# A change to a kernel

A Trainium2 kernel in raw Bass for eight cores. Each change is traced through the code before it is run; then its result is given, and at the end why.

## The inputs

From the reference program:

~~~python
kernel_name = 'mk_recurrent_d1_jaxref_1024_5a69b7'
def setup_inputs(seed: int = 0):
    np.random.seed(seed)
    _w = jnp.asarray
    def _L0_attn_setup():
        import jax, jax.numpy as jnp
        import numpy as np
        N_EMBD = 1024
        N_HEAD = 16
        HEAD_DIM = N_EMBD // N_HEAD
        LATENT_DIM = N_EMBD // 2
        B, T = (4, 2048)
        key = jax.random.key(seed)
        ks = jax.random.split(key, 5)
        def init(k, fan_in, fan_out):
            bound = 1.0 / np.sqrt(fan_in)
            return jax.random.uniform(k, (fan_in, fan_out), jnp.float32, -bound, bound)
        return {'x': jax.random.normal(ks[0], (B, T, N_EMBD), jnp.float32), 'Wc_down': init(ks[1], N_EMBD, LATENT_DIM), 'Wq_up': init(ks[2], LATENT_DIM, N_EMBD), 'Wkv_up': init(ks[3], LATENT_DIM, 2 * HEAD_DIM), 'Wc_proj': init(ks[4], N_EMBD, N_EMBD)}
    _L0_attn_in = _L0_attn_setup()
    def _L0_ffn_setup():
        import jax, jax.numpy as jnp
        import numpy as np
        DIM = 1024
        HIDDEN = 3072
        SCALE = 1.0 / 127.0
        def _dequant(w_int, dtype):
            return w_int.astype(dtype) * jnp.asarray(SCALE, dtype)
        key = jax.random.key(seed)
        k_x, k_g, k_u, k_d = jax.random.split(key, 4)
        x = jax.random.normal(k_x, (4, 2048, DIM), dtype=jnp.float32)
        w_gate = jax.random.randint(k_g, (HIDDEN, DIM), -127, 128, dtype=jnp.int32)
        w_up = jax.random.randint(k_u, (HIDDEN, DIM), -127, 128, dtype=jnp.int32)
        w_down = jax.random.randint(k_d, (DIM, HIDDEN), -127, 128, dtype=jnp.int32)
        return {'x': x, 'w_gate': w_gate, 'w_up': w_up, 'w_down': w_down}
    _L0_ffn_in = _L0_ffn_setup()
    _d = {
        "L0_attn_x": _L0_attn_in["x"],
        "L0_attn_Wc_down": _L0_attn_in["Wc_down"],
        "L0_attn_Wq_up": _L0_attn_in["Wq_up"],
        "L0_attn_Wkv_up": _L0_attn_in["Wkv_up"],
        "L0_attn_Wc_proj": _L0_attn_in["Wc_proj"],
        "L0_ffn_w_gate": _L0_ffn_in["w_gate"],
        "L0_ffn_w_up": _L0_ffn_in["w_up"],
        "L0_ffn_w_down": _L0_ffn_in["w_down"],
    }
    _x0 = _d["L0_attn_x"]
    _d["L0_attn_x"] = jax.random.normal(jax.random.fold_in(jax.random.key(seed), 1), (2, 8192, 1024), dtype=_x0.dtype)
    del _x0
    return _d
~~~

## The kernel

This version passes the check below. Parts that the changes do not touch are left out, as marked.

~~~python
from collections import deque
from contextlib import ExitStack
import numpy as np
import ml_dtypes
import concourse.bass as bass
import concourse.mybir as mybir
from concourse.bass_utils import run_bass_kernel_spmd
F32 = mybir.dt.float32
BF16 = mybir.dt.bfloat16
I32 = mybir.dt.int32
AF = mybir.ActivationFunctionType
ALU = mybir.AluOpType
# ... lines 13 to 16 left out
T = 8192
D = 1024
NH = 16
HD = 64
LAT = 512
FH = 3072
NG = T // 512
DK = D // 128
LK = LAT // 128
FM = FH // 128
# ... lines 27 to 29 left out
NBLK = NG // 4
XR = 4
WR = 3
DR = 9
PR = 7
NPASS = 4
LB = NG - 4
# ... lines 37 to 45 stand in the diff
    def __init__(self, sem, n, t):
        self.sem = sem
        self.n = n
        self.t = t
def x_place(j):
# ... lines 51 to 53 left out
class Plan:
    RATE = {"sync": 250.0, "gpsimd": 170.0}
    LATE = {"tensor": 150.0, "vector": 110.0, "scalar": 200.0, "gpsimd": 150.0, "sync": 0.0}
    def __init__(self):
        self.order = {k: [] for k in ("tensor", "vector", "scalar", "gpsimd", "sync")}
        self.count = {}
        self.at = {}
        self.freed = {}
        self.bank = {}
        self.buf = {}
# ... lines 64 to 70 stand in the diff
        t = self.T[engine]
        for ev in after:
# ... lines 73 to 80 stand in the diff
            t = self.expect(engine, c + (self.LATE[engine] if i else 0.0), after)
        if step is not None:
            self.order[engine].append(step)
        ev = None
        if sem is not None:
            n = self.count[sem] = self.count.get(sem, 0) + by
            ev = Event(sem, n, t + self.LATE[engine])
            self.at[name or step] = ev
        return ev
    def load(self, engine, step, kb, sem, after=()):
# ... lines 91 to 93 left out
        n = self.count[sem] = self.count.get(sem, 0) + 16
        ev = self.at[step] = Event(sem, n, self.dma_t[engine] + 4500.0)
        return ev
def make_plan():
    p = Plan()
    def now():
        return p.T["tensor"]
    def ready(*evs):
        t = 0.0
        for k in evs:
            if k is None:
# ... lines 105 to 111 stand in the diff
    h_free = []
    wd_free = [None] * DR
    x_tok = {}
    x_free = {}
# ... lines 116 to 127 left out
    t_mk = p.load("sync", ("mask",), 64, "mask")
# ... lines 129 to 131 left out
    t_cst = p.step("gpsimd", ("const",), 2100.0, sem="const")
    p.step("scalar", ("table",), 1300.0)
    free_banks = {4: [], 5: [], 7: []}
    def bank_t():
        if not free_banks:
            return INF
        return min(ready(*f) for f in free_banks.values())
    def take(job):
        b = min(free_banks, key=lambda k: ready(*free_banks[k]))
        fr = free_banks.pop(b)
        p.bank[job] = b
        p.freed[job] = fr
        return b, fr
    def give(b, evs):
        free_banks[b] = evs
    teff_tok = []
    def gen_teff():
# ... lines 149 to 157 left out
        for hf in range(2):
# ... lines 159 to 161 left out
            eng, c = ("scalar", 400.0) if hf == 0 else ("vector", 430.0)
# ... lines 163 to 209 left out
    k_tok = {}
    v_tok = {}
    kmx_tok = {}
    q_tok = {}
    bias_tok = {}
# ... lines 215 to 217 left out
    qT_free = [None, None]
    bnd_free = [None, None]
    q_done = set()
    slot_done = set()
    def gen_group(g):
        evs = []
        for jj in range(4):
# ... lines 225 to 234 left out
        yield lambda: 0.0 if g < 4 or g - 2 in q_done else INF
        par = g % 2
        oc = p.step("gpsimd", ("own", g), 1300.0, evs + (own_free[par] if g >= 4 else []), "own")
        own_tok[g] = oc
        if g >= 4:
# ... lines 240 to 253 stand in the diff
        xnT_free[0] = [mm, oc]
        yield lambda: max(ready(ksq), bank_t())
        b, fr = take(("ksum", g))
        mm = pe(("ksum", g), mm_cost(512), [ksq, t_cst] + fr, f"fill{b}")
# ... lines 258 to 264 left out
        b, fr = take(("lat", e))
# ... lines 266 to 276 left out
        for half in range(2):
# ... lines 278 to 287 left out
        q_tok[e] = qe
        sq = p.step("gpsimd", ("sq", e), 2200.0, [qe, sq_free[0]], "sq")
        red = None
        for half in range(2):
# ... lines 292 to 298 left out
        b, fr = take(("turn", e))
# ... lines 300 to 307 left out
        bias_tok[e] = a
        bnd_free[par] = a
    gu_tok = {}
    gu_free = [None] * WR
    wd_tok = {}
# ... lines 313 to 327 left out
    def load_wd(n):
        if n < 24 * NBLK:
            c, s = n % 24, n % DR
            p.before["wd", n] = [wd_free[s], wdb_tok[c] if n >= 24 else None, wd_wb[s]]
            wd_tok[n] = p.load("gpsimd" if n < 24 else "sync", ("wd", n), 512 if n < 24 else 256,
                               f"{'fd' if n < 24 else 'sd'}{s}", p.before["wd", n])
            wd_wb[s] = None
    def keep_wd(n):
        if n < 24:
            s = n % DR
            wdb_tok[n] = wd_wb[s] = p.load("sync", ("wd_out", n), 256, f"wb{s}", [wd_tok[n]])
    own_f_tok = {0: None}
# ... lines 340 to 343 left out
    acc_free = [None] * 4
    acc_open = [False] * 4
# ... lines 346 to 350 left out
    si_free = [None, None]
    fetched = set()
    ends = deque()
    held = [False, False]
# ... lines 355 to 360 stand in the diff
                               [own_spill[4 * b + tt], own_f_free[0]]) for tt in range(4)]
    def own_ready(b):
        if b == 0:
            return ready(*[own_tok.get(g) for g in range(4)])
        if b not in own_f_tok:
            if all(4 * b + tt in own_spill for tt in range(4)):
                load_own(b)
# ... lines 368 to 415 stand in the diff
            gu_free[s] = mm
            load_gu(n + WR)
            if n >= FM - DR and n < FM:
                load_wd(n - FM + DR)
        own_f_free[0] = mm
# ... lines 421 to 465 stand in the diff
            fetch(4 * b + tt, nh)
        steps = [(i, tt) for i in range(8) for tt in range(4)] + [(i, tt) for tt in range(4) for i in range(8, 12)]
        for i, tt in steps:
            n = n0 + i
# ... lines 470 to 474 left out
            bd, fr = bs[tt]
            job = ("sum", b, nh, tt)
            p.before[job] = (h_tok[0], None)
            sem = f"fill{bd}" if i == 11 else "wd_used" if tt == 3 else None
            mm = pe(job + (i,), 2 * mm_cost(512), ([wd_tok[n]] if tt == 0 else []) + ([h_tok[0]] + fr if i == 0 else []),
                    sem, name=job if i == 11 else ("wd_used", n))
# ... lines 481 to 490 left out
    def four_t():
        ts = sorted(ready(*f) for f in free_banks.values())
        return ts[3] if len(ts) > 3 else INF
    def fetch(e, nh):
        q = e % 2
        if e < LB and (e, nh) in s_spill and (e, nh) not in fetched and not held[q]:
            held[q] = True
            fetched.add((e, nh))
            p.before["s_in", e, nh] = si_free[q]
            si_tok[q] = p.load("sync", ("s_in", e, nh), 128, f"si{q}", [s_spill[(e, nh)], si_free[q]])
            p.before["xo", e, nh] = xo_free[q]
            xo_tok[q] = p.load("sync", ("xo", e, nh), 256, f"xo{q}", [xo_free[q]])
    def end_ready(e, nh, tt, half):
        if half == 0 and acc_open[tt]:
            return INF
        if half == 1:
            fetch(e, nh)
            if e < LB and (e, nh) not in fetched or LB <= e < NG - 2 and (e, nh) not in s_spill:
                return INF
        return 0.0
    def down_end(e, nh, tt, acc, bd=None):
# ... lines 512 to 538 left out
        acc_free[tt] = u1
# ... lines 540 to 542 left out
        if direct:
            p.before["u2", e, nh] = t_part
            u2 = p.step("vector", ("u2", e, nh), 690.0, [u1, t_part], "u2")
            over = nu == NU
            last = over and e >= LB and nh == 1
# ... lines 548 to 558 left out
        acc_open[tt] = False
        if tt < 2:
            fetch(e + 2, nh)
    units = p.units
    for e in range(NG):
        for hg in range(NPASS):
            order = [("full", t) for t in range(0, 4 * e, 2)] + [("dA", 4 * e), ("dB", 4 * e + 2)]
            if e == NG - 1 and hg == NPASS - 1:
                order = order[-2:] + order[:-2]
            for i, (kind, t) in enumerate(order):
                units.append((e, hg, kind, t, i == 0, i == len(order) - 1))
    NU = len(units)
# ... lines 571 to 579 left out
    p_tok = {}
    bufs = deque([(0, [t_cst]), (1, [t_cst])])
    av_free = [None]
    def p_prior(u):
        w = p.before["slot", u]
        return (True, None) if w is None else (w in av_tok, av_tok.get(w))
    def unit_t(u):
        e, hg, kind, t, first, last = units[u]
# ... lines 588 to 619 stand in the diff
            return INF
        return max(ready(p_tok.get(u), v_tok.get(t // 4)), ready(*av_free) if first and u else 0.0)
    def emit_av(u):
        e, hg, kind, t, first, last = units[u]
        mm = pe(("av", u), 8 * 30.0, [p_tok[u], v_tok[t // 4]] + (av_free if first else []), "av")
        av_tok[u] = mm
        if last:
            emit_norm(e, hg, mm)
# ... lines 628 to 641 left out
        b, fr = take(("yT", e, r))
        mm = pe(("yT", e, r), 4 * 56.0, [yt, t_id] + fr, f"fill{b}")
        y_free[r] = mm
        epi_done.add((e, r))
        ev = p.step("vector", ("yT", e, r), 430.0, [mm, yT_free[par]], f"read{b}", name=("yT_sb", e, r))
# ... lines 647 to 654 left out
        mm = None
        for nh in range(2):
# ... lines 657 to 687 left out
        def step(self):
            try:
                self.at = next(self.gen)
            except StopIteration:
                self.done = True
# ... lines 693 to 698 left out
    def ffn():
        for b in range(NBLK):
            yield from gen_gu(b)
            for nh in range(2):
                yield from (gen_down_alone(b, nh) if nu == NU else gen_down(b, nh))
    urgent = deque()
    background = deque()
# ... lines 706 to 712 stand in the diff
        yield lambda: ready(x_tok.get(12))
        load_gu(1)
        load_gu(2)
        t_wp[0] = p.load("gpsimd", ("wproj",), 4096, "wproj")
        yield lambda: ready(xn_tok.get(T // 128 - 1))
# ... lines 718 to 720 left out
    work = [Work(queries()), Work(gen_teff()), Work(groups())]
    lazy = Work(ffn())
    bg = [Work(ln_all()), Work(later())]
    def pump():
# ... lines 725 to 727 left out
        while moved:
            moved = False
            for w in list(bg):
                if w.done:
                    bg.remove(w)
                elif p.T["vector"] <= now() + (400.0 if len(xn_tok) >= 4 * PRO else 3000.0) and w.at() <= now() + 400.0:
# ... lines 734 to 812 stand in the diff
    def __init__(self, eng):
        self.eng = eng
        self.met = {}
    def wait_ge(self, sem, n):
        if self.met.get(id(sem), 0) < n:
            self.met[id(sem)] = n
            self.eng.wait_ge(sem, n)
def build_program():
# ... lines 821 to 827 left out
    wgu_d = nc.dram_tensor("wgu", [FM, 128, 2 * D], I32, kind="ExternalInput")
    wd_d = nc.dram_tensor("wd", [24, 128, 1024], I32, kind="ExternalInput")
# ... lines 830 to 843 left out
    teffk = sbuf("teffk", [128, DK, 128], BF16)
    teffv = sbuf("teffv", [128, DK, HD], BF16)
# ... lines 846 to 853 left out
    xnT = sbuf("xnT", [128, DK, 512], BF16)
    own_st = sbuf("own_st", [128, 2, DK, 128], BF16)
    own_f = sbuf("own_f", [128, 4, DK, 128], BF16)
# ... lines 857 to 865 left out
    h_sb = sbuf("h_sb", [128, FM, 512], BF16)
    wgu = sbuf("wgu_sb", [128, WR, 2, DK, 128], BF16)
    wdr = sbuf("wdr", [128, DR, 2, 512], BF16)
# ... lines 869 to 892 left out
    ps = es.enter_context(nc.psum_tensor("ps", [128, 4096], F32))
    def bank(b):
        return ps[:, b * 512:(b + 1) * 512]
# ... lines 896 to 903 left out
    units = p.units
    S = {name: es.enter_context(nc.semaphore(name)) for name in p.count}
    ident = ident_sb[:, 0:128]
    def point(ev):
        return S[ev.sem], ev.n
    def at(*step):
        return point(p.at[step])
# ... lines 911 to 915 left out
    def tensor_program(eng):
        pe = Queue(eng)
        def free(job):
            for ev in p.freed[job]:
                pe.wait_ge(*point(ev))
        for step in p.order["tensor"]:
            kind = step[0]
            if kind == "score":
                u = step[1]
                e, hg, unit, t, first, last = units[u]
                par, sb = e % 2, p.buf[u]
# ... lines 927 to 938 left out
                mm.then_inc(S["score"])
            elif kind == "av":
                u = step[1]
                e, hg, unit, t, first, last = units[u]
# ... lines 943 to 945 left out
                if first and u:
                    pe.wait_ge(*(at("y", e, hg - 1) if hg else at("y", e - 1, NPASS - 1)))
                for i in range(8):
                    tt, o, m = i // 4, i // 2 % 2, i % 2
                    c = AVB * 512 + (2 * m + o) * 65
                    blk = (o * 2 + tt) * 2 + m
# ... lines 952 to 957 stand in the diff
                if k2 == 0:
                    if kind == "gate":
                        pe.wait_ge(*at("gu", n))
                        for tt in range(4):
                            blk = n // FM
                            pe.wait_ge(*(at("own_in", 4 * blk + tt) if blk else at("own", tt)))
                    free((kind, n))
                for k in (2 * k2, 2 * k2 + 1):
# ... lines 966 to 988 stand in the diff
                n = (blk * 2 + nh) * 12 + i
                b = p.bank[job]
                if tt == 0:
                    pe.wait_ge(*at("wd", n))
                if i == 0:
                    pe.wait_ge(*at("h", blk * FM + FM - 1))
# ... lines 995 to 999 left out
                if i == 11:
                    mm.then_inc(S[f"fill{b}"])
                elif tt == 3:
                    mm.then_inc(S["wd_used"])
            elif kind == "xT":
                j = step[1]
                b = p.bank[step]
                pe.wait_ge(*at("xn", j))
                pe.wait_ge(*at("ident"))
                free(step)
                for c in range(DK):
# ... lines 1011 to 1034 stand in the diff
                pe.wait_ge(*at("const"))
                free(step)
                mm = eng.matmul(bank(b), ones_sb[:, :], ksq_sb[:, :], start=True, stop=True)
                mm.then_inc(S[f"fill{b}"])
            elif kind == "lat":
                e, m = step[1:]
                b = p.bank["lat", e]
                if m == 0:
                    pe.wait_ge(*at("own", e))
# ... lines 1044 to 1048 left out
                if m == LK - 1:
                    mm.then_inc(S[f"fill{b}"])
            elif kind == "q":
                e, half, m2 = step[1:]
# ... lines 1053 to 1062 left out
                if m2 == 1:
                    mm.then_inc(S[f"fill{b}"])
            elif kind == "qsum":
                e, half = step[1:]
# ... lines 1067 to 1072 left out
                mm.then_inc(S[f"fill{b}"])
# ... lines 1074 to 1142 left out
        for step in p.order["scalar"]:
# ... lines 1144 to 1214 left out
        for step in p.order["vector"]:
# ... lines 1216 to 1256 left out
                v.tensor_copy(kT[:, g * 512:(g + 1) * 512], bank(p.bank["K", g])).then_inc(S[f"read{p.bank['K', g]}"])
# ... lines 1258 to 1332 left out
                v.tensor_tensor(pv, pv, mk, ALU.mult).then_inc(S["cut_v"])
# ... lines 1334 to 1394 left out
                v.scalar_tensor_tensor(gv, t_sb[:, :], 1.0, gv, ALU.add, ALU.mult).then_inc(S["h1"])
# ... lines 1396 to 1445 left out
    def gpsimd_program(g_eng):
# ... lines 1447 to 1449 left out
        for step in p.order["gpsimd"]:
# ... lines 1451 to 1536 left out
                g_eng.tensor_tensor(pv, pv, mk, ALU.mult).then_inc(S["cut_g"])
# ... lines 1538 to 1551 left out
            elif kind == "wd":
# ... lines 1553 to 1556 left out
                g_eng.dma_start(wdr[:, n % DR, :, :].rearrange("p a c -> p (a c)"),
                                wd_d[n, :, :]).then_inc(S[f"fd{n % DR}"], 16)
            elif kind == "out":
                e, nh, sem = step[1:]
                pool.wait_ge(*at("res", e, nh))
                g_eng.dma_start(out_d[e * 128:(e + 1) * 128, half_row(nh)], acc_sb[:, e % 4, :]).then_inc(S[sem], 16)
# ... lines 1563 to 1576 left out
    def sync_program(s_eng):
        sp = Queue(s_eng)
        for step in p.order["sync"]:
            kind = step[0]
            if kind == "x":
                j = step[1]
                if p.before["x", j] is not None:
                    sp.wait_ge(*point(p.before["x", j]))
                s_eng.dma_start(x_tile(j), xb_d[j * 128:(j + 1) * 128, :]).then_inc(S[f"x{x_place(j)}"], 16)
            elif kind == "xo_last":
                q = step[1]
                sp.wait_ge(*point(p.before["xo_last", q]))
# ... lines 1589 to 1595 left out
            elif kind == "own_out":
                g = step[1]
                sp.wait_ge(*at("own", g))
                s_eng.dma_start(own_d[g, :, :],
                                own_tile(g).rearrange("p k n -> p (k n)")).then_inc(S[f"os{g % 2}"], 16)
# ... lines 1601 to 1607 stand in the diff
                n = step[1]
                for ev in p.before["gu", n]:
                    if ev is not None:
                        sp.wait_ge(*point(ev))
                s_eng.dma_start(wgu[:, n % WR, :, :, :].rearrange("p a k c -> p (a k c)"),
                                wgub_d[n % FM, :, :]).then_inc(S[f"sg{n % WR}"], 16)
            elif kind == "gu_out":
                n = step[1]
                sp.wait_ge(*at("gu", n))
                s_eng.dma_start(wgub_d[n, :, :],
                                wgu[:, n % WR, :, :, :].rearrange("p a k c -> p (a k c)")).then_inc(S[f"gub{n % WR}"], 16)
            elif kind == "wd":
                n = step[1]
                for ev in p.before["wd", n]:
                    if ev is not None:
                        sp.wait_ge(*point(ev))
                s_eng.dma_start(wdr[:, n % DR, :, :].rearrange("p a c -> p (a c)"),
                                wdb_d[n % 24, :, :]).then_inc(S[f"sd{n % DR}"], 16)
            elif kind == "wd_out":
                n = step[1]
                sp.wait_ge(*at("wd", n))
                s_eng.dma_start(wdb_d[n, :, :],
                                wdr[:, n % DR, :, :].rearrange("p a c -> p (a c)")).then_inc(S[f"wb{n % DR}"], 16)
            elif kind == "s_out":
                e, nh = step[1:]
                sp.wait_ge(*at("s", e, nh))
                s_eng.dma_start(s_d[e, :, half_row(nh)], s_st[:, nh, :]).then_inc(S[f"sp{nh}"], 16)
            elif kind == "s_in":
                e, nh = step[1:]
                sp.wait_ge(*at("s_out", e, nh))
                if p.before[step] is not None:
                    sp.wait_ge(*point(p.before[step]))
                s_eng.dma_start(s_in[:, e % 2, :], s_d[e, :, half_row(nh)]).then_inc(S[f"si{e % 2}"], 16)
            elif kind == "xo":
                e, nh = step[1:]
                if p.before[step] is not None:
                    sp.wait_ge(*point(p.before[step]))
                s_eng.dma_start(xo_t[:, e % 2, :], xo_d[e * 128:(e + 1) * 128, half_row(nh)]).then_inc(S[f"xo{e % 2}"], 16)
            elif kind == "out":
                e, nh, sem = step[1:]
                sp.wait_ge(*at("res", e, nh))
                s_eng.dma_start(out_d[e * 128:(e + 1) * 128, half_row(nh)], acc_sb[:, e % 4, :]).then_inc(S[sem], 16)
# ... lines 1650 to 1656 left out
    for u, (e, hg, unit, t, first, last) in enumerate(units):
# ... lines 1658 to 1674 left out
    key = (4 * np.arange(32)[None, :] + np.asarray(cls)[:, None]).reshape(128, 1)
    qry = (4 * np.arange(32) + i)[None, :]
    m32 = (key <= qry).astype(np.float32)
    one = np.concatenate([m32, np.ones((128, 32), np.float32)], axis=1)
    two = np.concatenate([np.zeros((128, 32), np.float32), m32], axis=1)
# ... lines 1680 to 1685 left out
    wgu = np.stack([chunks(wg), chunks(wu)], axis=2).reshape(FM, 128, 2 * D)
# ... lines 1687 to 1714 left out
~~~

## The check

Each version is built for the chip and then run in the instruction-level simulator with its race detector on. The run must end, and the outputs must be finite and agree with the reference within bounds. A version can fail by a data race, a semaphore race, a deadlock, NaN or inf, wrong values, a read of memory that it has not written, or a refusal by the build. The simulator fills memory that was never written with NaN and refuses most reads of bytes that still belong to an earlier tile.

## Change 1, to the kernel above

~~~diff
--- before.py
+++ after.py
@@ -37,9 +37,9 @@
 PRO = 4
 SCALE3 = 0.25 * SIG ** 3
 INF = 1e18
-PE_WORK = 1191e3
-SPARE = 40e3
-KEEP = 5
+KEEP = 4
+SWITCH = 95.0
+MARGIN = 350.0
 AVB = 6
 class Event:
     __slots__ = ("sem", "n", "t")
@@ -64,7 +64,7 @@
         self.slot = {}
         self.before = {}
         self.units = []
-        self.pe_work = 0.0
+        self.mode = "full"
         self.T = {k: 0.0 for k in self.order}
         self.dma_t = {"sync": 0.0, "gpsimd": 0.0}
     def expect(self, engine, cost, after=()):
@@ -73,8 +73,6 @@
             if ev is not None:
                 t = max(t, ev.t)
         self.T[engine] = t + cost
-        if engine == "tensor":
-            self.pe_work += cost
         return t + cost
     def step(self, engine, step, cost=0.0, after=(), sem=None, by=1, name=None):
         for i, c in enumerate(cost if isinstance(cost, list) else [cost]):
@@ -105,7 +103,10 @@
                 return INF
             t = max(t, k.t)
         return t
-    def pe(step, cost, after=(), sem=None, name=None):
+    def pe(step, cost, after=(), sem=None, name=None, mode="full"):
+        if mode != p.mode:
+            p.T["tensor"] += SWITCH
+            p.mode = mode
         return p.step("tensor", step, cost, after, sem, 1, name)
     def mm_cost(cols):
         return max(29.0, cols / 2.4 + 2)
@@ -240,14 +241,22 @@
             own_spill[g] = p.load("sync", ("own_out", g), 256, f"os{par}", [oc])
         yield lambda: max(ready(*teff_tok, *evs) if len(teff_tok) == 2 else INF, bank_t())
         b, fr = take(("K", g))
-        mm = pe(("K", g), DK * mm_cost(512), evs + teff_tok + fr, f"fill{b}")
+        for k2 in range(DK // 2):
+            mm = pe(("K", g, k2), 2 * mm_cost(512), evs + teff_tok + fr if k2 == 0 else [],
+                    f"fill{b}" if k2 == DK // 2 - 1 else None, name=("K", g))
+            if k2 < DK // 2 - 1:
+                yield lambda: 0.0
         kev = p.step("vector", ("K", g), 690.0, [mm], f"read{b}", name=("kT", g))
         give(b, [kev])
         k_tok[g] = kev
         ksq = p.step("gpsimd", ("ksq", g), 1100.0, [kev, ksq_free[0]], "ksq")
         yield lambda: bank_t()
         b, fr = take(("V", g))
-        mm = pe(("V", g), 4 * DK * mm_cost(64), fr, f"fill{b}")
+        for jj in range(4):
+            mm = pe(("V", g, jj), DK * mm_cost(64), fr if jj == 0 else [], f"fill{b}" if jj == 3 else None,
+                    name=("V", g))
+            if jj < 3:
+                yield lambda: 0.0
         vev = p.step("vector", ("V", g), 430.0, [mm, t_cst], f"read{b}", name=("v", g))
         give(b, [vev])
         v_tok[g] = vev
@@ -355,6 +364,7 @@
     kept = {}
     h_tok = [None]
     own_f_free = [None]
+    lazy_mode = ["half"]
     def load_own(b):
         p.before["own_f", b] = own_f_free[0]
         own_f_tok[b] = [p.load("sync", ("own_in", 4 * b + tt), 256, f"ow{tt}",
@@ -368,48 +378,68 @@
             else:
                 return INF
         return ready(*own_f_tok[b])
+    def two_t():
+        ts = sorted(ready(*f) for f in free_banks.values())
+        return ts[1] if len(ts) > 1 else INF
+    def parted(job):
+        return p.at[("phase",) + job].t + 250.0
     def gen_gu(b):
         for m in range(FM):
             n = b * FM + m
             s = n % WR
             gr = m % 2
+            alone = nu == NU
+            lazy_mode[0] = "full" if alone else "half"
             if m == 0:
-                yield lambda: max(own_ready(b), ready(gu_tok.get(n)), bank_t())
+                yield lambda: max(own_ready(b), ready(gu_tok.get(n)), bank_t() if alone else two_t())
                 if b == 0:
                     own_f_tok[0] = [own_tok[g] for g in range(4)]
             else:
-                yield lambda: max(ready(gu_tok.get(n)), bank_t())
+                yield lambda: max(ready(gu_tok.get(n)), bank_t() if alone else two_t())
             keep_gu(n)
-            bg, fr = take(("gate", n))
-            for k2 in range(DK // 2):
-                mm = pe(("gate", n, k2), 2 * mm_cost(512), [gu_tok[n]] + own_f_tok[b] + fr if k2 == 0 else [],
-                        f"fill{bg}" if k2 == DK // 2 - 1 else None, name=("gate", n))
-                if k2 < DK // 2 - 1:
-                    yield lambda: 0.0
-            alone = nu == NU
             p.before["h1", n] = g_free[gr]
             p.before["tanh", n] = t_free[0]
+            bg, fr = take(("gate", n))
             if alone:
+                for k2 in range(DK // 2):
+                    mm = pe(("gate", n, k2), 2 * mm_cost(512), [gu_tok[n]] + own_f_tok[b] + fr if k2 == 0 else [],
+                            f"fill{bg}" if k2 == DK // 2 - 1 else None, name=("gate", n))
+                    if k2 < DK // 2 - 1:
+                        yield lambda: 0.0
                 th = p.step("scalar", ("tanh_p", n), 480.0, [mm, t_free[0]], "tanh", name=("tanh", n))
                 h1 = p.step("vector", ("h1_p", n), 690.0, [th, g_free[gr]], f"read{bg}", name=("h1", n))
                 give(bg, [h1])
                 t_free[0] = h1
+                yield lambda: bank_t()
+                bu, fr = take(("up", n))
+                for k2 in range(DK // 2):
+                    mm = pe(("up", n, k2), 2 * mm_cost(512), fr if k2 == 0 else [],
+                            f"fill{bu}" if k2 == DK // 2 - 1 else None, name=("up", n))
+                    if k2 < DK // 2 - 1:
+                        yield lambda: 0.0
+                up = mm
             else:
+                bu, fr2 = take(("up", n))
+                for ph in range(2):
+                    if ph:
+                        yield lambda: parted(("gu2", n))
+                    for k2 in range(DK // 2):
+                        end = ph and k2 == DK // 2 - 1
+                        up = pe(("gu2", n, ph, k2), 2 * mm_cost(512),
+                                [gu_tok[n]] + own_f_tok[b] + fr + fr2 if ph + k2 == 0 else [],
+                                f"fill{bu}" if end else "phase" if k2 == DK // 2 - 1 else None,
+                                name=("up", n) if end else ("phase", "gu2", n), mode="half")
+                        if end:
+                            mm = p.step("tensor", None, 4.0, [], f"fill{bg}", name=("gate", n))
+                        elif k2 < DK // 2 - 1:
+                            yield lambda: 0.0
                 gc = p.step("vector", ("gate", n), 690.0, [mm, g_free[gr]], f"read{bg}", name=("gate_sb", n))
                 give(bg, [gc])
                 th = p.step("scalar", ("tanh", n), 480.0, [gc, t_free[0]], "tanh", name=("tanh", n))
-            yield lambda: bank_t()
-            bu, fr = take(("up", n))
-            for k2 in range(DK // 2):
-                mm = pe(("up", n, k2), 2 * mm_cost(512), fr if k2 == 0 else [],
-                        f"fill{bu}" if k2 == DK // 2 - 1 else None, name=("up", n))
-                if k2 < DK // 2 - 1:
-                    yield lambda: 0.0
-            if not alone:
                 h1 = p.step("vector", ("h1", n), 690.0, [th], "h1")
                 t_free[0] = h1
             p.before["h2", n] = list(h_free)
-            h2 = p.step("vector", ("h2", n), 690.0, [h1, mm] + h_free, f"read{bu}", name=("h", n))
+            h2 = p.step("vector", ("h2", n), 690.0, [h1, up] + h_free, f"read{bu}", name=("h", n))
             g_free[gr] = h2
             give(bu, [h2])
             h_tok[0] = h2
@@ -421,45 +451,63 @@
         if b + 1 < NBLK:
             own_ready(b + 1)
     def gen_down(b, nh):
-        mm = None
         n0 = (b * 2 + nh) * 12
         accd = [None] * 4
+        lazy_mode[0] = "half"
         for half in range(2):
-            for tt in range(4):
-                e = 4 * b + tt
-                job = ("down", b, nh, half, tt)
-                yield lambda: max(ready(wd_tok.get(n0 + 6 * half), h_tok[0]), bank_t(), end_ready(e, nh, tt, half))
-                bd, fr = take(job)
-                if half == 0:
-                    acc_open[tt] = True
-                    if tt >= 2:
-                        fetch(e - 2, nh)
-                for i2 in range(6):
-                    n = n0 + 6 * half + i2
-                    if i2 > 0:
-                        yield lambda: ready(wd_tok.get(n))
-                    if tt == 0:
-                        keep_wd(n)
-                        if b + 1 < NBLK:
-                            own_ready(b + 1)
-                    sem = f"fill{bd}" if i2 == 5 else "wd_used" if tt == 3 else None
-                    mm = pe(job + (i2,), 2 * mm_cost(512), [wd_tok[n]] + ([h_tok[0]] + fr if i2 == 0 else []),
-                            sem, name=job if i2 == 5 else ("wd_used", n))
-                    if tt == 3:
-                        wd_free[n % DR] = mm
-                        load_wd(n + DR)
-                p.before[job] = (h_tok[0], acc_free[tt])
-                accd[tt] = p.step("vector", job, 690.0, [mm, acc_free[tt] if half == 0 else accd[tt]],
-                                  f"read{bd}", name=("acc", b, nh, half, tt))
-                if half == 1:
-                    background.append(down_end(e, nh, tt, accd[tt]))
-                give(bd, [accd[tt]])
+            for tp in range(2):
+                tts = (2 * tp, 2 * tp + 1)
+                yield lambda: max(ready(wd_tok.get(n0 + 6 * half), h_tok[0]), two_t(),
+                                  *[end_ready(4 * b + tt, nh, tt, half) for tt in tts])
+                banks = []
+                frs = []
+                for tt in tts:
+                    bd, fr = take(("down", b, nh, half, tt))
+                    banks.append(bd)
+                    frs += fr
+                    if half == 0:
+                        acc_open[tt] = True
+                        if tt >= 2:
+                            fetch(4 * b + tt - 2, nh)
+                for ph in range(2):
+                    for i2 in range(6):
+                        n = n0 + 6 * half + i2
+                        if ph and i2 == 0:
+                            yield lambda: parted(("down2", b, nh, half, tp))
+                        elif i2 or ph:
+                            yield lambda: ready(wd_tok.get(n))
+                        if tp == 0 and ph == 0:
+                            keep_wd(n)
+                            if b + 1 < NBLK:
+                                own_ready(b + 1)
+                        end = ph and i2 == 5
+                        over = tp and ph
+                        mm = pe(("down2", b, nh, half, tp, ph, i2), 2 * mm_cost(512),
+                                [wd_tok[n]] + ([h_tok[0]] + frs if ph + i2 == 0 else []),
+                                f"fill{banks[1]}" if end else "wd_used" if over else "phase" if i2 == 5 else None,
+                                name=("down", b, nh, half, tts[1]) if end else ("wd_used", n) if over
+                                else ("phase", "down2", b, nh, half, tp), mode="half")
+                        if end:
+                            mm2 = mm
+                            mm = p.step("tensor", None, 4.0, [], f"fill{banks[0]}", name=("down", b, nh, half, tts[0]))
+                        if over:
+                            wd_free[n % DR] = mm
+                            load_wd(n + DR)
+                for tt, bd, m1 in zip(tts, banks, (mm, mm2)):
+                    job = ("down", b, nh, half, tt)
+                    p.before[job] = (h_tok[0], acc_free[tt])
+                    accd[tt] = p.step("vector", job, 690.0, [m1, acc_free[tt] if half == 0 else accd[tt]],
+                                      f"read{bd}", name=("acc", b, nh, half, tt))
+                    if half == 1:
+                        background.append(down_end(4 * b + tt, nh, tt, accd[tt]))
+                    give(bd, [accd[tt]])
         if nh == 1:
             h_free[0] = mm
             del h_free[1:]
     def gen_down_alone(b, nh):
         mm = None
         n0 = (b * 2 + nh) * 12
+        lazy_mode[0] = "full"
         yield lambda: max(ready(wd_tok.get(n0), h_tok[0]), four_t())
         bs = [take(("sum", b, nh, tt)) for tt in range(4)]
         for tt in range(2):
@@ -588,32 +636,25 @@
         if not p_prior(u)[0]:
             return INF
         return max(ready(k_tok.get(t // 4), q_tok.get(e)), ready(bias_tok.get(e)) - 1500.0)
-    def emit_scores(us):
-        jobs = []
-        p.T["tensor"] += 94.0
-        for u in us:
-            e, hg, kind, t, first, last = units[u]
-            w = 64 if kind == "dB" else 128
-            sb, fr = bufs.popleft()
-            p.buf[u] = sb
-            p.freed["score", u] = fr
-            mm = pe(("score", u), 2 * (2.0 + w / 1.2), fr + [k_tok[t // 4], q_tok[e]], "score")
-            jobs.append((u, sb, mm))
-        p.T["tensor"] += 104.0
-        for u, sb, mm in jobs:
-            e, hg, kind, t, first, last = units[u]
-            ex = p.step("scalar", ("exp", u), 632.0 if kind == "dB" else 996.0,
-                        [mm, p_prior(u)[1], bias_tok[e], t_cst if kind == "dB" else None], "exp")
-            bufs.append((sb, [ex]))
-            p.at["p", u] = ex
-            if kind != "full":
-                on_v = max(p.T["vector"], ex.t) <= max(p.T["gpsimd"], ex.t) + 700.0
-                ex = p.step("vector" if on_v else "gpsimd", ("cut", u), 430.0 if on_v else 1150.0, [ex, t_mk],
-                            "cut_v" if on_v else "cut_g", name=("p", u))
-            p_tok[u] = ex
-            if last and hg == NPASS - 1:
-                qT_free[e % 2] = bufs[-1][1][0]
-                slot_done.add(e)
+    def emit_score(u):
+        e, hg, kind, t, first, last = units[u]
+        w = 64 if kind == "dB" else 128
+        sb, fr = bufs.popleft()
+        p.buf[u] = sb
+        p.freed["score", u] = fr
+        mm = pe(("score", u), 2 * (2.0 + w / 1.2), fr + [k_tok[t // 4], q_tok[e]], "score", mode="half")
+        ex = p.step("scalar", ("exp", u), 632.0 if kind == "dB" else 996.0,
+                    [mm, p_prior(u)[1], bias_tok[e], t_cst if kind == "dB" else None], "exp")
+        bufs.append((sb, [ex]))
+        p.at["p", u] = ex
+        if kind != "full":
+            on_v = max(p.T["vector"], ex.t) <= max(p.T["gpsimd"], ex.t) + 700.0
+            ex = p.step("vector" if on_v else "gpsimd", ("cut", u), 430.0 if on_v else 1150.0, [ex, t_mk],
+                        "cut_v" if on_v else "cut_g", name=("p", u))
+        p_tok[u] = ex
+        if last and hg == NPASS - 1:
+            qT_free[e % 2] = bufs[-1][1][0]
+            slot_done.add(e)
     def av_t(u):
         e, hg, kind, t, first, last = units[u]
         if last and e > 0 and (e - 1, hg // 2) not in epi_done:
@@ -706,7 +747,6 @@
     t_wp = [None]
     nu = 0
     na = 0
-    nbuf = 2
     def later():
         yield lambda: ready(x_tok.get(8))
         load_gu(0)
@@ -734,79 +774,79 @@
                     w.step()
                     moved = True
                     break
+    buffers_out = False
     while True:
         pump()
         while urgent:
             work.insert(0, Work(urgent.popleft()))
         work = [w for w in work if not w.done]
         t0 = now()
-        best = None
-        def offer(at, what):
-            nonlocal best
-            if at < INF and (best is None or best[0] > t0) and (best is None or at < best[0]):
-                best = (max(at, t0) if at > t0 else t0, what)
-        if nu < NU:
-            short = units[nu][0] < 4 or any(w.at() < t0 + 2000.0 for w in work)
-            if nbuf == 2 and not short and 4 in free_banks and 5 in free_banks:
-                ev = free_banks.pop(4) + free_banks.pop(5)
-                bufs.appendleft((2, ev))
-                nbuf = 3
-            elif nbuf == 3 and short:
-                i = [sb for sb, fr in bufs].index(2)
-                give(4, bufs[i][1])
-                give(5, bufs[i][1])
-                del bufs[i]
-                nbuf = 2
-        single = lazy.done or nbuf == 2 and (NU - nu) * 985.0 + SPARE > PE_WORK - p.pe_work + (NU - nu) * 100.0
-        if nu < NU:
-            n = 0
-            at = 0.0
-            while n < nbuf and nu + n < NU and unit_t(nu + n) < INF:
-                tn = max(unit_t(nu + n), ready(*bufs[n][1]))
-                if n >= (1 if single else 2) and tn > t0:
-                    break
-                at = max(at, tn)
-                n += 1
-            if n >= 2 or n and (single or nu + n == NU or units[nu + n][0] > units[nu][0]):
-                offer(at, ("s", n))
-        kept_av = 0
-        while na + kept_av < nu and av_t(na + kept_av) <= t0 and not units[na + kept_av][5]:
-            kept_av += 1
-        if na < nu and (kept_av >= KEEP or units[min(na + kept_av, NU - 1)][5]):
-            offer(av_t(na), ("v", na))
-        for w in work:
-            offer(w.at(), ("w", w))
-        if not lazy.done:
-            offer(lazy.at(), ("w", lazy))
-        if na < nu:
-            offer(av_t(na), ("v", na))
-        if nu == NU and nbuf:
-            nbuf = 0
+        if nu == NU and not buffers_out:
+            buffers_out = True
             for sb, fr in bufs:
                 give(2 * sb, fr)
                 give(2 * sb + 1, fr)
             continue
-        if best is None:
-            live = [w for w in bg if not w.done and w.at() < INF]
-            if live:
-                live[0].step()
-                continue
-            assert na == NU and lazy.done and not work, (nu, na, lazy.done, len(work))
-            break
-        kind, what = best[1]
-        if best[0] > t0:
-            live = [w for w in bg if not w.done and w.at() <= best[0] and p.T["vector"] <= best[0]]
-            if live:
-                live[0].step()
-                continue
-        if kind == "s":
-            emit_scores(range(nu, nu + what))
-            nu += what
-        elif kind == "v":
-            emit_av(what)
+        at_s = max(unit_t(nu), ready(*bufs[0][1])) if nu < NU else INF
+        blocked = nu < NU and not p_prior(nu)[0]
+        stock = 0
+        while na + stock < nu and av_t(na + stock) <= t0:
+            stock += 1
+        at_v = av_t(na) if na < nu else INF
+        at_w, w_next = INF, None
+        for w in work:
+            if w.at() < INF and (w_next is None or at_w > t0 and w.at() < at_w):
+                at_w, w_next = w.at(), w
+        at_l = INF if lazy.done else lazy.at()
+        lazy_full = lazy_mode[0] == "full"
+        short = nu < NU and units[nu][0] < 5
+        act_left = p.T["scalar"] - t0
+        full = [(at_v, "v"), (at_w, "w")]
+        half = [(at_s, "s")] + ([] if lazy_full else [(at_l, "l")])
+        if lazy_full:
+            full.append((at_l, "l"))
+        pick = None
+        if p.mode == "half":
+            if at_s <= t0:
+                pick = "s"
+            elif stock >= KEEP or blocked and at_v <= t0:
+                pick = "v"
+            elif short and at_w <= t0:
+                pick = "w"
+            elif not lazy_full and at_l <= t0:
+                pick = "l"
+        else:
+            if at_s <= t0 and act_left < MARGIN + 400.0:
+                pick = "s"
+            elif at_v <= t0 and (stock > 1 or not at_w <= t0):
+                pick = "v"
+            elif at_w <= t0:
+                pick = "w"
+        if pick is None:
+            cand = (half + full) if p.mode == "half" else (full + half)
+            when, pick = min(cand, key=lambda c: max(c[0], t0))
+            if when >= INF:
+                live = [w for w in bg if not w.done and w.at() < INF]
+                if live:
+                    live[0].step()
+                    continue
+                assert na == NU and lazy.done and not work, (nu, na, lazy.done, len(work))
+                break
+            if when > t0:
+                live = [w for w in bg if not w.done and w.at() <= when and p.T["vector"] <= when]
+                if live:
+                    live[0].step()
+                    continue
+        if pick == "s":
+            emit_score(nu)
+            nu += 1
+        elif pick == "v":
+            emit_av(na)
             na += 1
+        elif pick == "w":
+            w_next.step()
         else:
-            what.step()
+            lazy.step()
     p.step("sync", ("end",))
     return p
 class Queue:
@@ -952,6 +992,57 @@
                     mm = eng.matmul(ps[:, c:c + 65], pv[:, blk * 128:(blk + 1) * 128], vaug[:, t + tt, 0:65],
                                     start=first and i == 0, stop=last and tt == 1, skip_group_check=True)
                 mm.then_inc(S["av"])
+            elif kind == "gu2":
+                n, ph, k2 = step[1:]
+                s, bg, bu = n % WR, p.bank["gate", n], p.bank["up", n]
+                if ph + k2 == 0:
+                    pe.wait_ge(*at("gu", n))
+                    for tt in range(4):
+                        blk = n // FM
+                        pe.wait_ge(*(at("own_in", 4 * blk + tt) if blk else at("own", tt)))
+                    free(("gate", n))
+                    free(("up", n))
+                if ph == 1 and k2 == 0:
+                    pe.wait_ge(*at("phase", "gu2", n))
+                low, high = (bu, bg) if ph else (bg, bu)
+                for k in (2 * k2, 2 * k2 + 1):
+                    opens, ends = ph == 0 and k == 0, ph == 1 and k == DK - 1
+                    m_low = eng.matmul(bank(low), wgu[0:64, s, ph, k, :], own_f[0:64, :, k, :],
+                                       start=opens, stop=ends)
+                    m_high = eng.matmul(bank(high), wgu[64:128, s, 1 - ph, k, :], own_f[64:128, :, k, :],
+                                        start=opens, stop=ends)
+                if k2 == DK // 2 - 1 and ph == 0:
+                    m_high.then_inc(S["phase"])
+                elif k2 == DK // 2 - 1:
+                    m_low.then_inc(S[f"fill{bu}"])
+                    m_high.then_inc(S[f"fill{bg}"])
+            elif kind == "down2":
+                blk, nh, half, tp, ph, i2 = step[1:]
+                n = (blk * 2 + nh) * 12 + 6 * half + i2
+                job = [("down", blk, nh, half, 2 * tp + i) for i in range(2)]
+                pe.wait_ge(*at("wd", n))
+                if ph + i2 == 0:
+                    pe.wait_ge(*at("h", blk * FM + FM - 1))
+                    free(job[0])
+                    free(job[1])
+                if ph == 1 and i2 == 0:
+                    pe.wait_ge(*at("phase", "down2", blk, nh, half, tp))
+                t_low, t_high = 2 * tp + ph, 2 * tp + 1 - ph
+                b_low, b_high = p.bank[job[ph]], p.bank[job[1 - ph]]
+                for j in range(2):
+                    m = 12 * half + 2 * i2 + j
+                    opens, ends = ph == 0 and i2 + j == 0, ph == 1 and i2 + j == 6
+                    m_low = eng.matmul(bank(b_low), h_sb[0:64, m, t_low * 128:(t_low + 1) * 128],
+                                       wdr[0:64, n % DR, j, :], start=opens, stop=ends)
+                    m_high = eng.matmul(bank(b_high), h_sb[64:128, m, t_high * 128:(t_high + 1) * 128],
+                                        wdr[64:128, n % DR, j, :], start=opens, stop=ends)
+                if ph == 1 and i2 == 5:
+                    m_low.then_inc(S[f"fill{b_low}"])
+                    m_high.then_inc(S[f"fill{b_high}"])
+                elif ph == 0 and i2 == 5:
+                    m_high.then_inc(S["phase"])
+                elif ph == 1 and tp == 1:
+                    m_high.then_inc(S["wd_used"])
             elif kind in ("gate", "up"):
                 n, k2 = step[1:]
                 b, s, a = p.bank[kind, n], n % WR, 0 if kind == "gate" else 1
@@ -966,23 +1057,6 @@
                     mm = eng.matmul(bank(b), wgu[:, s, a, k, :], own_f[:, :, k, :], start=k == 0, stop=k == DK - 1)
                 if k2 == DK // 2 - 1:
                     mm.then_inc(S[f"fill{b}"])
-            elif kind == "down":
-                blk, nh, half, tt, i2 = step[1:]
-                job = step[:5]
-                n = (blk * 2 + nh) * 12 + 6 * half + i2
-                b = p.bank[job]
-                pe.wait_ge(*at("wd", n))
-                if i2 == 0:
-                    pe.wait_ge(*at("h", blk * FM + FM - 1))
-                    free(job)
-                for j in range(2):
-                    m = 12 * half + 2 * i2 + j
-                    mm = eng.matmul(bank(b), h_sb[:, m, tt * 128:(tt + 1) * 128], wdr[:, n % DR, j, :],
-                                    start=i2 + j == 0, stop=i2 == 5 and j == 1)
-                if i2 == 5:
-                    mm.then_inc(S[f"fill{b}"])
-                elif tt == 3:
-                    mm.then_inc(S["wd_used"])
             elif kind == "sum":
                 blk, nh, tt, i = step[1:]
                 job = step[:4]
@@ -1011,24 +1085,28 @@
                     mm = eng.transpose(bank16(b)[:, c * 128:(c + 1) * 128], xn[:, j % 4, c * 128:(c + 1) * 128], ident)
                 mm.then_inc(S[f"fill{b}"])
             elif kind == "K":
-                g = step[1]
-                b = p.bank[step]
-                for jj in range(4):
-                    pe.wait_ge(*at("xnT", 4 * g + jj))
-                pe.wait_ge(*at("teff_sb", 0))
-                pe.wait_ge(*at("teff_sb", 1))
-                free(step)
+                g, k2 = step[1:]
+                b = p.bank["K", g]
+                if k2 == 0:
+                    for jj in range(4):
+                        pe.wait_ge(*at("xnT", 4 * g + jj))
+                    pe.wait_ge(*at("teff_sb", 0))
+                    pe.wait_ge(*at("teff_sb", 1))
+                    free(("K", g))
+                for k in (2 * k2, 2 * k2 + 1):
+                    mm = eng.matmul(bank(b), teffk[:, k, :], xnT[:, k, :], start=k == 0, stop=k == DK - 1)
+                if k2 == DK // 2 - 1:
+                    mm.then_inc(S[f"fill{b}"])
+            elif kind == "V":
+                g, jj = step[1:]
+                b = p.bank["V", g]
+                if jj == 0:
+                    free(("V", g))
                 for k in range(DK):
-                    mm = eng.matmul(bank(b), teffk[:, k, :], xnT[:, k, :], start=k == 0, stop=k == DK - 1)
-                mm.then_inc(S[f"fill{b}"])
-            elif kind == "V":
-                b = p.bank[step]
-                free(step)
-                for jj in range(4):
-                    for k in range(DK):
-                        mm = eng.matmul(bank(b)[:, jj * 64:(jj + 1) * 64], xnT[:, k, jj * 128:(jj + 1) * 128],
-                                        teffv[:, k, :], start=k == 0, stop=k == DK - 1)
-                mm.then_inc(S[f"fill{b}"])
+                    mm = eng.matmul(bank(b)[:, jj * 64:(jj + 1) * 64], xnT[:, k, jj * 128:(jj + 1) * 128],
+                                    teffv[:, k, :], start=k == 0, stop=k == DK - 1)
+                if jj == 3:
+                    mm.then_inc(S[f"fill{b}"])
             elif kind == "ksum":
                 b = p.bank[step]
                 pe.wait_ge(*at("ksq", step[1]))
@@ -1601,7 +1679,7 @@
             elif kind == "own_in":
                 g = step[1]
                 sp.wait_ge(*at("own_out", g))
-                sp.wait_ge(*at("up", g // 4 * FM - 1))
+                sp.wait_ge(*point(p.before["own_f", g // 4]))
                 s_eng.dma_start(own_f[:, g % 4, :, :].rearrange("p k n -> p (k n)"),
                                 own_d[g, :, :]).then_inc(S[f"ow{g % 4}"], 16)
             elif kind == "gu":
~~~

### Trace

1. Hunks, in order.
- Constants: `PE_WORK` and `SPARE` go; `KEEP` becomes 4; `SWITCH` and `MARGIN` are added.
- `Plan`: `pe_work` becomes `mode`. `pe()` charges a switch time.
- `gen_group`: K is cut into 4 steps, V into 4. Banks, `fill{b}`, and names ("K", g), ("V", g) are touched.
- `gen_gu`: gate and up become a `gu2` job over two banks with a new semaphore "phase"; the alone path keeps the old form.
- `gen_down`: token tiles go in pairs over two banks in two phases.
- `emit_score` handles one unit; the third score buffer (banks 4, 5) is gone; the main loop picks by mode.
- Tensor program: `gu2` and `down2` enter, `down` leaves, K and V are split.
- Sync program: `own_in` waits on `p.before["own_f", g // 4]`.

2. Names. Are removed names still used? `pe_work`, `nbuf`, `PE_WORK` and `SPARE` disappear from every printed line with their users. `mm2` is set when `end` holds, before the `zip`. `up` is set in both branches before h2. `parted` reads `p.at[("phase",) + job]`; for `gu2` the event is made at ph 0, k2=3 under `("phase", "gu2", n)`, and the lambda runs only at ph 1. All are defined in time.

3. K and V. K has k2=0..3, k = 0,1 up to 6,7, `start=k == 0` and `stop=k == DK - 1`. The plan counts `fill{b}` at k2=3, and the program increments at `k2 == DK // 2 - 1`, the same place. V counts at jj=3 and increments at jj=3. Can other work between the pieces disturb the inputs? `xnT_free[0] = [mm, oc]` is set after V, where `mm` is the jj=3 event. The bank is out of `free_banks` until `give`. V's four groups share a bank, but each is finished before the next `start`, so clearing the bits loses no open sum. That closes K and V.

4. `gu2` arithmetic. Phase 0: `low, high` = (bg, bu). m_low uses `wgu[0:64, s, 0]` (gate) into bg; m_high uses `wgu[64:128, s, 1]` (up) into bu. Phase 1: low = bu with index 1 (up, rows 0-63), high = bg with index 0 (gate, rows 64-127). Each bank receives both halves of its own product, 8 values of k each. `opens` is true once per bank (phase 0, k=0), `ends` once (phase 1, k=7). The two accumulations sit in different banks, so neither `start` clears the other's bits. Operands start together at partition 0 or 64, and the output is [128, 512] fp32, one bank: legal.

5. Could two row tiles write one bank at once? The Trainium skill's PSUM page warns that different row tiles must not write one bank at the same time and that software must order them. Inside a phase, rows 0-63 always use `low` and rows 64-127 always `high`. At the exchange, phase 1 k2=0 does `pe.wait_ge(*at("phase", "gu2", n))`, met by `m_high.then_inc(S["phase"])` on the last matmul of phase 0. The m_low before it carries no increment; is it finished? The TensorE page states that matmuls complete in program order, so the later one's completion covers it. Only the tensor queue increments "phase", and the plan counts it in that queue's order, so no other increment meets the wait. Score units placed between use banks 0-3, outside the pool while units remain. The exchange is ordered.

6. Counts at the end of `gu2`. The plan makes `fill{bu}` for ("up", n), then a `None` step with `fill{bg}` for ("gate", n); `None` is not appended to the order. The program puts the first on m_low (low = bu in phase 1), the second on m_high. They match. Even if a vector read of bu began while m_high still writes bg, the two would be in different banks.

7. Release of weights and activations. In the half path `mm` is the gate event, on the final m_high. `gu_free[s] = mm` and `own_f_free[0] = mm` therefore cover every `gu2` read of the slot and of `own_f`. Would the old wait on ("up", …) have covered m_high? No, and the sync line now waits on `p.before["own_f", g // 4]`, which `load_own` takes from `own_f_free[0]`. Could it be `None`? For b=1 the first call to `own_ready(1)` follows `own_f_free[0] = mm` of `gen_gu(0)`. In the alone path `mm` is the last up matmul. Good for both paths.

8. `down2` by hand, b=0, nh=0, half=0, tp=0. Phase 0: t_low=0 into bank job[0], t_high=1 into job[1]. Phase 1: t_low=1 into job[1], t_high=0 into job[0]. `m = 12*half + 2*i2 + j` runs 0..11. `i2 + j == 6` holds only for i2=5, j=1, so `ends` is true once per bank. Last trip: half=1, tp=1: m 12..23, tiles 2 and 3. Each tile gets both 64-row halves of 12 blocks, per half.

9. `down2` semaphores. Phase 0, i2=5: "phase" in plan and program, also for tp=1, since `over = tp and ph` is 0. Phase 1, tp=1, i2 0..4: "wd_used" in both. Phase 1, i2=5: plan `fill{banks[1]}` then `fill{banks[0]}`; program b_low = job[1], b_high = job[0]. Equal. `zip(tts, banks, (mm, mm2))` pairs banks[0] with the m_high event, banks[1] with m_low's. Accumulation into SBUF then starts from the right bank.

10. Weight ring. Each half walks six chunks four times (tp, ph) and frees them only when `over`; DR is 9. Half 0 holds 0-5 and has 6-8 loaded; the frees at tp=1 ph=1 load 9-14. Nothing in a half needs a chunk whose load waits for that same half's end. The last free, i2=5, uses `mm` = the fill of banks[0] on the last matmul. `keep_wd` runs at tp=0, ph=0, and `load_wd` waits on `wd_wb[s]`. `h_free[0] = mm` is again the last matmul. No early overwrite.

11. Deadlock in the planner? `two_t()` asks for two of banks 4, 5, 7; once held, the steps need only `wd_tok` and the phase time, so the banks come back. `end_ready` for a pair fetches e of parity 0 and 1, two different `held` slots. For b=3, tp=0 it waits for the spilled sums of e=12, 13 holding no bank, while attention goes on. `buffers_out` gives banks 0-3 back once. Plan events exist before anything that waits for them, so the printed runtime waits follow plan order and form no cycle.

12. Scores. `emit_score` takes one buffer, with `at_s` requiring `ready(*bufs[0][1])` and `unit_t(nu)`, which holds `p_prior`. Dropping buffer 2 leaves banks 4 and 5 to the pool only. The score matmuls and the vector and scalar readers for gate, h2 and down are left out; their printed event and bank names are unchanged.

13. Weighing. No fault was met in names, counts, banks or frees. The riskiest new access is phase 1's write of a bank the other row tile wrote; `pe.wait_ge(*at("phase", "gu2", n))` and its `down2` twin close it. Remaining doubt lies in left-out readers and in a planner stall that cannot be ruled out on paper. The forecast is that the check will be passed.

Verdict before the run: it passes the check (chance of passing: 82 in 100).

### Result

The version passed the check.

## Why change 1 passed

A near version failed with a data race:

~~~text
PsumBankConflict: PSUM bank conflict (core 0): PE WRITE(ps) and the earlier PE WRITE(ps) both use PSUM bank 7, partitions 0-31, and nothing orders them: the earlier instruction is PE instruction #2588 and engine PE is only synchronized with PE instructions through #2568. PSUM collision: two Tensor Engine matmuls from different row tiles (stationary operands at SBUF partitions 64 and 0, tiling mode 64x128) write the same PSUM bank quadrant (partitions 0-127 and 0-127) without ordering. The PE array runs different row tiles of one tiling mode concurrently; on trn2 this is NRT error 1004 (PSUM_COLLISION) at 4 or more fp32 columns per matmul and silently wrong sums at 1-2 columns.
[cut]
~~~

From that version to this one:

~~~diff
--- before.py
+++ after.py
@@ -383,5 +383,5 @@
         return ts[1] if len(ts) > 1 else INF
     def parted(job):
-        return INF if p.order["tensor"][-1][:len(job)] == job else 0.0
+        return p.at[("phase",) + job].t + 250.0
     def gen_gu(b):
         for m in range(FM):
@@ -423,10 +423,11 @@
                 for ph in range(2):
                     if ph:
-                        yield lambda: parted(("gu2", n, 0))
+                        yield lambda: parted(("gu2", n))
                     for k2 in range(DK // 2):
                         end = ph and k2 == DK // 2 - 1
                         up = pe(("gu2", n, ph, k2), 2 * mm_cost(512),
                                 [gu_tok[n]] + own_f_tok[b] + fr + fr2 if ph + k2 == 0 else [],
-                                f"fill{bu}" if end else None, name=("up", n), mode="half")
+                                f"fill{bu}" if end else "phase" if k2 == DK // 2 - 1 else None,
+                                name=("up", n) if end else ("phase", "gu2", n), mode="half")
                         if end:
                             mm = p.step("tensor", None, 4.0, [], f"fill{bg}", name=("gate", n))
@@ -473,5 +474,5 @@
                         n = n0 + 6 * half + i2
                         if ph and i2 == 0:
-                            yield lambda: parted(("down2", b, nh, half, tp, 0))
+                            yield lambda: parted(("down2", b, nh, half, tp))
                         elif i2 or ph:
                             yield lambda: ready(wd_tok.get(n))
@@ -484,6 +485,7 @@
                         mm = pe(("down2", b, nh, half, tp, ph, i2), 2 * mm_cost(512),
                                 [wd_tok[n]] + ([h_tok[0]] + frs if ph + i2 == 0 else []),
-                                f"fill{banks[1]}" if end else "wd_used" if over else None,
-                                name=("down", b, nh, half, tts[1]) if end else ("wd_used", n), mode="half")
+                                f"fill{banks[1]}" if end else "wd_used" if over else "phase" if i2 == 5 else None,
+                                name=("down", b, nh, half, tts[1]) if end else ("wd_used", n) if over
+                                else ("phase", "down2", b, nh, half, tp), mode="half")
                         if end:
                             mm2 = mm
@@ -1001,4 +1003,6 @@
                     free(("gate", n))
                     free(("up", n))
+                if ph == 1 and k2 == 0:
+                    pe.wait_ge(*at("phase", "gu2", n))
                 low, high = (bu, bg) if ph else (bg, bu)
                 for k in (2 * k2, 2 * k2 + 1):
@@ -1008,5 +1012,7 @@
                     m_high = eng.matmul(bank(high), wgu[64:128, s, 1 - ph, k, :], own_f[64:128, :, k, :],
                                         start=opens, stop=ends)
-                if ph == 1 and k2 == DK // 2 - 1:
+                if k2 == DK // 2 - 1 and ph == 0:
+                    m_high.then_inc(S["phase"])
+                elif k2 == DK // 2 - 1:
                     m_low.then_inc(S[f"fill{bu}"])
                     m_high.then_inc(S[f"fill{bg}"])
@@ -1020,4 +1026,6 @@
                     free(job[0])
                     free(job[1])
+                if ph == 1 and i2 == 0:
+                    pe.wait_ge(*at("phase", "down2", blk, nh, half, tp))
                 t_low, t_high = 2 * tp + ph, 2 * tp + 1 - ph
                 b_low, b_high = p.bank[job[ph]], p.bank[job[1 - ph]]
@@ -1032,4 +1040,6 @@
                     m_low.then_inc(S[f"fill{b_low}"])
                     m_high.then_inc(S[f"fill{b_high}"])
+                elif ph == 0 and i2 == 5:
+                    m_high.then_inc(S["phase"])
                 elif ph == 1 and tp == 1:
                     m_high.then_inc(S["wd_used"])
~~~

The easiest place to break is the exchange between phases. In `gu2`, phase 0 lets rows 0-63 write `bg` and rows 64-127 write `bu`; `low, high = (bu, bg) if ph else (bg, bu)` then swaps them. `down2` swaps `b_low` and `b_high` likewise. So a phase 1 matmul writes a bank that the other row tile has just written.

The PSUM skill page quotes the rule: different row tiles may not access one bank at the same time, and software must order them. The message applies the same rule.

`pe.wait_ge(*at("phase", "gu2", n))` and its `down2` twin supply the order. Each is met by `m_high.then_inc(S["phase"])` on phase 0's last matmul, and the TensorE page says matmuls complete in program order, so the preceding `m_low` is covered.

The near version lacked both increments and both waits. Its `parted` only returned `INF` while the last planned tensor step belonged to phase 0, which asks for another step in between and orders no completion. The message names bank 7, row tiles at partitions 64 and 0 in mode 64x128, and gives the earlier write as PE instruction #2588, while PE is synchronized only through #2568. Among the printed matmuls only the exchanges in `gu2` and `down2` let both row tiles write one pool bank with no `free` wait between, and the repair orders exactly those two; the message does not say which of them it met.

The trace in hindsight. The forecast was right. Step 5 decided it: it found the bank exchange, cited the row-tile rule and closed it with the phase wait, and the near version's run confirms that hazard. Steps 8 and 9 checked `down2`'s bank swap, its 12 blocks per half and its increments against the plan; its wait is named only in step 13. Step 12 rested on left-out score matmuls and readers. The pass settles, for the simulator, the doubts step 13 left open: those readers and a planner stall. On a chip this version is not run.

To carry over. When a change splits matmuls into row tiles that swap PSUM banks between phases, check that a completion increment on the last matmul of one phase is waited for before the first of the next, or that an explicit drain stands between them; for the race detector, another matmul placed between them in issue order does not do this.
